# Cross-attention followed by a top-2 mixture of experts plus shared expert

A Trainium2 kernel in raw Bass, and a series of changes to it. Each change is traced through the code, then its result is given.

The kernel projects layer-normed tokens and the raw context batch by batch, runs grouped softmax attention over `NG` head groups, and adds the output projection into `xres`. A second layer norm feeds a router, a shared expert computed in `FC` chunks, and expert blocks that are read from and written to DRAM. Each engine has its own instruction stream, and only explicit semaphores order them; several semaphores start at a non-zero count through `sem_inc`, so first uses pass. The buffers of the projection phase (`PB`) and of the expert phase (`FB`, `EB`) share one SBUF tensor, `work`. The eight PSUM banks are reused phase by phase: transposes, router products, shared expert and expert blocks each take banks by number.

## The inputs

The reference program's inputs, by name, type and shape:

~~~text
x: float32 [4, 512, 256]
ctx_1024: float32 [4, 512, 256]
L0_xattn_Wq: float32 [256, 256]
L0_xattn_bq: float32 [256]
L0_xattn_Wo: float32 [256, 256]
L0_xattn_bo: float32 [256]
L0_ffn_gate_w: float32 [8, 256]
L0_ffn_gate_b: float32 [8]
L0_ffn_w1: float32 [8, 256, 352]
L0_ffn_b1: float32 [8, 352]
L0_ffn_w3: float32 [8, 256, 352]
L0_ffn_b3: float32 [8, 352]
L0_ffn_w2: float32 [8, 352, 256]
L0_ffn_b2: float32 [8, 256]
L0_ffn_sw1: float32 [256, 352]
L0_ffn_sb1: float32 [352]
L0_ffn_sw3: float32 [256, 352]
L0_ffn_sb3: float32 [352]
L0_ffn_sw2: float32 [352, 256]
L0_ffn_sb2: float32 [256]
~~~

## The kernel

This version passes the check below. Parts that the changes do not touch are left out, as marked.

~~~python
from contextlib import ExitStack
import concourse.bass as bass
from concourse import mybir
ALU = mybir.AluOpType
ACT = mybir.ActivationFunctionType
AX_X = mybir.AxisListType.X
F32 = mybir.dt.float32
BF16 = mybir.dt.bfloat16
I32 = mybir.dt.int32
P = 128
EPS = 1e-5
TOP_K = 2
def xattn_moe_kernel(nc, x, ctx_in, wq, bq, wo, bo, gate_wt, gate_b, w1, b1, w3, b3, w2, b2,
                     sw1, sb1, sw3, sb3, sw2, sb2, out):
    B, S, D = x.shape
    T = B * S
    NT = T // P
    TB = S // P
    DK = 16
    H = D // DK
    GH = 4
    NG = H // GH
    KC = D // P
    E, _, F = w1.shape
    FC = -(-F // P)
    FL = F - (FC - 1) * P
    MAX_BLOCKS = (T * TOP_K + E * (P - 1)) // P
    REG = T + P
    SPARE = E * REG
    SPARE_BLOCKS = MAX_BLOCKS - T * TOP_K // P
    assert S == 512 and D == 256 and H == 16 and FL % 32 == 0 and FL < P
    SCALE = float(DK) ** -0.5
# ... lines 33 to 35 left out
    q_dram = nc.dram_tensor("q_parts", (B, 3 * NG, DK, GH * S), BF16).ap()
    k_dram = nc.dram_tensor("k_parts", (B, 3 * NG, DK, GH * S), BF16).ap()
    xs_dram = nc.dram_tensor("slot_rows", (SPARE + SPARE_BLOCKS * P, D), F32).ap()
    os_dram = nc.dram_tensor("block_results", (MAX_BLOCKS * P, D), F32).ap()
    with ExitStack() as stack:
        def sb(name, shape, dt=F32):
            return stack.enter_context(nc.sbuf_tensor(name, shape, dt))
        def sem(name):
            return stack.enter_context(nc.semaphore(name))
# ... lines 45 to 49 left out
        wo_sb = sb("wo_sb", [P, NG, D])
        ident = sb("ident", [P, P])
        ident_b = sb("ident_b", [P, P], BF16)
        stats = sb("stats", [P, TB, 6])
# ... lines 54 to 68 left out
        sb13_sb = sb("sb13_sb", [P, FC, 2])
        gw_sb = sb("gw_sb", [P, KC, E])
        gb_sb = sb("gb_sb", [P, E])
        W13_N, W2_N, B13_N = E * KC * 2 * F, E * FC * D, E * 2 * F
        QK_N, V_N, PR_N, VG_N = NG * GH * S // 2, NT * D, 8 * S, 2 * TB * GH * 32
        arena = sb("arena", [P, max(W13_N + W2_N + B13_N, 2 * QK_N + V_N + PR_N + VG_N)])
        q_st = arena[:, 0:QK_N].bitcast(BF16).rearrange("p (g h s) -> p g h s", g=NG, h=GH)
        k_st = arena[:, QK_N:2 * QK_N].bitcast(BF16).rearrange("p (g h s) -> p g h s", g=NG, h=GH)
        o = 2 * QK_N
        v_all = arena[:, o:o + V_N].rearrange("p (j g d h) -> p j g d h", j=NT, g=NG, h=GH)
        o += V_N
        probs = arena[:, o:o + PR_N].rearrange("p (r s) -> p r s", r=8)
        o += PR_N
        v_grp = arena[:, o:o + VG_N].rearrange("p (r j h d) -> p r j h d", r=2, j=TB, h=GH)
        w13_sb = arena[:, 0:W13_N].rearrange("p (e k f) -> p e k f", e=E, k=KC)
        w2_sb = arena[:, W13_N:W13_N + W2_N].rearrange("p (e c d) -> p e c d", e=E, c=FC)
        b13_sb = arena[:, W13_N + W2_N:W13_N + W2_N + B13_N].rearrange("p (e f) -> p e f", e=E)
        PB = [("cst", 2 * TB * D), ("xT", KC * S), ("cT", KC * S), ("kf", KC * S), ("qf", KC * S),
              ("qparts", 3 * KC * S // 2), ("kparts", 3 * KC * S // 2)]
        FB = [("x2T", KC * T), ("sa", 2 * S), ("sz", 2 * S), ("shT", FC * S),
              ("xb", 2 * D), ("eo", 2 * D)]
        EB = [("xbT", 2 * D), ("ez", 2 * F), ("eh", 2 * F), ("ehT", 2 * FC * P)]
        assert sum(n for _, n in EB) <= KC * (T - S)
        work = sb("work", [P, max(sum(n for _, n in PB), sum(n for _, n in FB))])
        def carve(parts):
            at, got = 0, {}
            for name, n in parts:
                got[name] = work[:, at:at + n]
                at += n
            return got
        pb, fb, eb = carve(PB), carve(FB), carve(EB)
        cst = pb["cst"].rearrange("p (r j d) -> p r j d", r=2, j=TB)
        xT = pb["xT"].rearrange("p (k s) -> p k s", k=KC)
        cT = pb["cT"].rearrange("p (k s) -> p k s", k=KC)
        kf = pb["kf"].rearrange("p (k s) -> p k s", k=KC)
        qf = pb["qf"].rearrange("p (k s) -> p k s", k=KC)
        qparts = pb["qparts"].bitcast(BF16).rearrange("p (t k s) -> p t k s", t=3, k=KC)
        kparts = pb["kparts"].bitcast(BF16).rearrange("p (t k s) -> p t k s", t=3, k=KC)
        x2T = fb["x2T"].rearrange("p (b k s) -> p b k s", b=B, k=KC)
        sh_a = fb["sa"].rearrange("p (r s) -> p r s", r=2)
        sh_z = fb["sz"].rearrange("p (r s) -> p r s", r=2)
        sh_hT = fb["shT"].rearrange("p (c s) -> p c s", c=FC)
        xb = fb["xb"].rearrange("p (r d) -> p r d", r=2)
        xbT = eb["xbT"].rearrange("p (r k s) -> p r k s", r=2, k=KC)
        e_a, e_c = fb["sa"][:, 0:F], fb["sa"][:, F:2 * F]
        e_z = eb["ez"].rearrange("p (r f) -> p r f", r=2)
        e_h = eb["eh"].rearrange("p (r f) -> p r f", r=2)
        e_hT = eb["ehT"].rearrange("p (r c s) -> p r c s", r=2, c=FC)
        e_o = fb["eo"].rearrange("p (r d) -> p r d", r=2)
        gath = fb["x2T"][:, 0:4 * TOP_K * D].rearrange("p (r k d) -> p r k d", r=4, k=TOP_K)
        lg = sb("lg", [P, NT, E])
        lsh = sb("lsh", [P, NT, E])
# ... lines 121 to 153 left out
        ps = stack.enter_context(nc.psum_tensor("ps", [P, 8, 512], F32))
# ... lines 155 to 172 left out
        s_xTp = sem("s_xTp")
        s_cT = sem("s_cT")
        s_xT = sem("s_xT")
        s_kp = sem("s_kp")
        s_qp = sem("s_qp")
        s_kf = sem("s_kf")
        s_qf = sem("s_qf")
        s_vp = sem("s_vp")
        s_v = sem("s_v")
# ... lines 182 to 189 left out
        s_rc = sem("s_rc")
        s_mp = sem("s_mp")
        s_mT = sem("s_mT")
        s_s2 = sem("s_s2")
        s_exp = sem("s_exp")
        s_pv = sem("s_pv")
        s_pvc = sem("s_pvc")
        s_vg = sem("s_vg")
        s_norm = sem("s_norm")
        s_gTp = sem("s_gTp")
        s_gT = sem("s_gT")
        s_gp = sem("s_gp")
        s_gl = sem("s_gl")
        s_lsh = sem("s_lsh")
        s_lex = sem("s_lex")
        s_sel = sem("s_sel")
        s_cnt = sem("s_cnt")
        s_cntc = sem("s_cntc")
        s_slots = sem("s_slots")
        s_fill = sem("s_fill")
        s_blk = sem("s_blk")
        s_place = sem("s_place")
        s_scat = sem("s_scat")
        s_up1 = sem("s_up1")
        s_a1 = sem("s_a1")
# ... lines 215 to 233 left out
        s_out = sem("s_out")
        def loop(eng, lo, hi, body):
            with eng.Fori(lo, hi) as i:
                body(i)
        def pairs(eng, n, body):
            with eng.Fori(0, n // 2) as r:
                for par in range(2):
                    body(2 * r + par, par, r)
        SR = 7 * DK
        PRE = 2 * GH * TB + 1
        PER = NG * (GH * TB + 1)
        BR, BS2, BPV = 0, 3, 7
        def ring_base(b):
            return PRE + PER + (PER + TB) * (b - 1) if not isinstance(b, int) or b else PRE
# ... lines 248 to 257 left out
        def kinds(b, g):
            first, last = isinstance(b, int) and b == 0, isinstance(b, int) and b == B - 1
            return not first, not (last and g >= NG - 2), not (last and g == NG - 1)
        def batch_units(b):
            at, offs = 0, []
            for g in range(NG):
                offs.append(at)
                at += len(step_units(g, *kinds(b, g)))
            return offs, at
        def bank_of(b, k):
            return (ring_base(b if isinstance(b, int) and b == 0 else 1) + k) % 3
        RING_END = ring_base(B - 1) + batch_units(B - 1)[1]
        block = stack.enter_context(nc.Block())
        @block.sync
        def _(sp):
# ... lines 273 to 275 left out
            def load(b, r, n):
                if n:
                    sp.wait_ge(s_cTp, 2 * (b - 1))
                sp.dma_start(cst[:, r, :, :], ctx_v[b]).then_inc(s_c[r], 16)
# ... lines 280 to 297 left out
            for n, bias in enumerate((sb1, sb3)):
                sp.dma_start(sb13_sb[:, 0:FC - 1, n], bias[0:(FC - 1) * P].rearrange("(c p) -> p c", p=P)).then_inc(s_sw, 16)
                sp.dma_start(sb13_sb[0:FL, FC - 1, n:n + 1], bias[(FC - 1) * P:F].rearrange("(p a) -> p a", a=1)).then_inc(s_sw, 16)
            sp.dma_start(gw_sb[:, :, :], gate_wt.rearrange("(k p) e -> p k e", p=P)).then_inc(s_sw, 16)
            sp.dma_start(gb_sb[:, :], gate_b.rearrange("(a e) -> a e", a=1).to_broadcast([P, E])).then_inc(s_sw, 16)
            sp.dma_start(xs_dram[SPARE:SPARE + SPARE_BLOCKS * P, :].rearrange("(n p) d -> p n d", p=P),
                         zrow[:, :].rearrange("p (a d) -> p a d", a=1).to_broadcast([P, SPARE_BLOCKS, D])).then_inc(s_zero, 16)
            def parts_out(b, par, r):
                for ready, parts, dram, s in ((s_ks, kparts, k_dram, s_kd), (s_qs, qparts, q_dram, s_qd)):
                    sp.wait_ge(ready, b + 2)
                    sp.dma_start(dram[b].rearrange("(n g) d (h s) -> (g d h) n s", g=NG // KC, s=S),
                                 parts.rearrange("p t k s -> p (t k) s")).then_inc(s, 16)
# ... lines 310 to 332 left out
            def mrow(b, g, n):
                sp.wait_ge(s_mT, n + 1)
                for part in range(2):
                    sp.dma_start(q_st[SR + part:SR + part + 1, g, :, :],
                                 mT[GH * TB * part:GH * TB * (part + 1), :]).then_inc(s_mrow[g], 16)
            mrow(0, 0, 0)
            def steps(b):
                _, _, _ = kinds(b, 0)
# ... lines 341 to 366 left out
            def first_slot(n):
                return sp.value_load(blkrow[0:1, bass.ds(n, 1)], min_val=0, max_val=SPARE + (SPARE_BLOCKS - 1) * P)
            def rows_in(n, par, at):
                sp.wait_ge(s_xbp, n + 1)
                sp.dma_start(xb[:, par, :], xs_dram[bass.ds(at, P), :]).then_inc(s_xb[par], 16)
            def results_out(n, par):
                sp.wait_ge(s_oe, n + 3)
                sp.dma_start(os_dram.rearrange("(n p) d -> n p d", p=P)[n], e_o[:, par, :]).then_inc(s_os[par], 16)
            AHEAD = 4
# ... lines 376 to 381 left out
            def blocks(n, par, r):
                rows_in(n + AHEAD, par, first_slot(n + AHEAD))
                results_out(n, par)
            NP = (MAX_BLOCKS - AHEAD) // 2 * 2
# ... lines 386 to 395 left out
        def _(pool):
            chain = [0]
            def link(ins):
                chain[0] += 1
                ins.then_inc(s_pool, 1)
                pool.wait_ge(s_pool, chain[0])
            pool.memset(wo_sb[:, :, :], 0.0).then_inc(s_const, 1)
            pool.memset(sw2_sb[:, FC - 1, :], 1.0).then_inc(s_const, 1)
            pool.memset(zrow[:, :], 0.0).then_inc(s_const, 1)
            link(pool.memset(ident[:, :], 0.0))
            link(pool.memset(ident_b[:, :], 0.0))
            link(pool.memset(tri[:, :], 1.0))
            for m in (ident, ident_b):
                pool.affine_select(out=m[:, :], in_=m[:, :], compare_op=ALU.not_equal, fill=1.0, base=0,
                                   pattern=[[-1, P]], channel_multiplier=1).then_inc(s_const, 1)
# ... lines 411 to 424 left out
            def split(b):
                pool.wait_ge(s_kf, 2 * b + 4)
                pool.wait_ge(s_kd, 16 * (b + 1))
                pool.wait_ge(s_pool, 4 + 3 * b)
# ... lines 429 to 438 left out
            def v_group(b, g):
                i = NG * b + g
                if i >= 2:
                    pool.wait_ge(s_pv, TB * (i - 1) + 2)
                pool.tensor_copy(v_grp[:, g % 2, :, :, 0:DK],
                                 v_all[:, TB * b:TB * b + TB, g, :, :].rearrange("p j d h -> p j h d")).then_inc(s_vg, 1)
# ... lines 445 to 454 left out
            pool.wait_ge(s_place, 1)
            pool.wait_ge(s_os[0], 16 * ((MAX_BLOCKS + 1) // 2) + 16)
            pool.wait_ge(s_os[1], 16 * (MAX_BLOCKS // 2) + 16)
            for j in range(NT):
                if j >= 4:
                    pool.wait_ge(s_fin, j - 3)
                for k in range(TOP_K):
                    pool.indirect_dma_start(
                        out=gath[:, j % 4, k, :], out_offset=None, in_=os_dram,
                        in_offset=bass.IndirectOffsetOnAxis(ap=place[:, k, j:j + 1], axis=0)).then_inc(s_g[j % 4], 16)
        @block.scalar
        def _(act):
            for s, n in ((s_cT, 2), (s_xT, 2), (s_kf, 2), (s_qf, 2), (s_exp, 2), (s_gT, 2),
                         (s_xbe, 1), (s_h, 2), (s_hT, 1)):
                act.sem_inc(s, n)
            act.wait_ge(s_bq, 16)
            act.activation(bqs_sb[:, :], bq_sb[:, :], ACT.Copy, scale=SCALE).then_inc(s_act, 1)
            def rstd_guess(n):
                act.wait_ge(s_var, n + 1)
                act.activation(lnv[:, :], var[:, :], ACT.Ln).then_inc(s_act, 1)
                act.wait_ge(s_act, n + 2)
                act.activation(y0[:, :], lnv[:, :], ACT.Exp, scale=-0.5).then_inc(s_y0, 1)
            for n in range(B):
                rstd_guess(n)
            def evac(b):
                act.wait_ge(s_kp, 2 * b + 2)
                for c in range(KC):
                    act.wait_ge(s_cTp, 2 * b + c + 1)
                    act.activation(cT[:, c, :], ps[:, 2 + c, :], ACT.Copy).then_inc(s_cT, 1)
                act.wait_ge(s_qp, 2 * b + 2)
                for c in range(KC):
                    act.wait_ge(s_xTp, 2 * b + c + 1)
                    act.activation(xT[:, c, :], ps[:, c, :], ACT.Copy).then_inc(s_xT, 1)
                act.wait_ge(s_vp, 2 * b + 2)
                act.wait_ge(s_ks, b + 1)
                for c in range(KC):
                    act.wait_ge(s_kp, 2 * b + c + 3)
                    act.activation(kf[:, c, :], ps[:, 6 + c, :], ACT.Identity, bias=bq_sb[:, c:c + 1]).then_inc(s_kf, 1)
                act.wait_ge(s_qs, b + 1)
                for c in range(KC):
                    act.wait_ge(s_qp, 2 * b + c + 3)
                    act.activation(qf[:, c, :], ps[:, 4 + c, :], ACT.Identity, bias=bqs_sb[:, c:c + 1],
                                   scale=SCALE).then_inc(s_qf, 1)
            act.wait_ge(s_act, 1)
            loop(act, 0, B, evac)
            def exps(i):
                for t in range(TB):
                    act.wait_ge(s_pv, TB * i + t + 1)
                    for q in range(2):
                        act.wait_ge(s_s2, 2 * TB * i + 2 * t + q + 1)
                        r = 4 * (t % 2) + 2 * q
                        act.activation(probs[:, r:r + 2, :], ps[:, BS2 + 2 * q:BS2 + 2 * q + 2, :],
                                       ACT.Exp).then_inc(s_exp, 1)
            act.wait_ge(s_v, 2 + 2 * B)
            for i in range(NG):
                exps(i)
            def exps_and_guess(b):
                for g in range(NG):
                    exps(NG * b + g)
                    if g == 1:
                        rstd_guess(B - 1 + b)
            loop(act, 1, B, exps_and_guess)
            def x2T_evac(b, bank):
                for c in range(KC):
                    act.wait_ge(s_gTp, 2 * b + c + 1)
                    act.activation(x2T[:, b, c, :], ps[:, bank + c, :], ACT.Copy).then_inc(s_gT, 1)
            def exp_logits(part, lo, hi):
                act.wait_ge(s_lsh, part + 1)
                act.activation(lex[:, lo:hi, :], lsh[:, lo:hi, :], ACT.Exp).then_inc(s_lex, 1)
            def sh_first(b, c):
                rows = P if c < FC - 1 else FL
                act.wait_ge(s_up1, FC * b + c + 1)
                act.activation(sh_a[0:rows, c % 2, :], ps[0:rows, 2 * (c % 2), :], ACT.Identity,
                               bias=sb13_sb[0:rows, c, 0:1]).then_inc(s_a1, 1)
            def sh_silu(b, c):
                rows = P if c < FC - 1 else FL
                act.wait_ge(s_z1, FC * b + c + 1)
                if c == 0:
                    act.wait_ge(s_dn1, 4 * b + 4)
                act.activation(sh_hT[0:rows, c, :], sh_z[0:rows, c % 2, :], ACT.Silu).then_inc(s_h1, 1)
            def shared(b):
                sh_first(b, 0)
                sh_first(b, 1)
                sh_silu(b, 0)
                sh_first(b, 2)
                sh_silu(b, 1)
                sh_silu(b, 2)
            x2T_evac(0, 3)
            x2T_evac(1, 3)
            rstd_guess(2 * B - 1)
            for b in range(2, B - 1):
                x2T_evac(b, 3)
            exp_logits(0, 0, NT - TB)
            sh_first(0, 0)
            x2T_evac(B - 1, 4)
            sh_first(0, 1)
            sh_silu(0, 0)
            sh_first(0, 2)
            sh_silu(0, 1)
            sh_silu(0, 2)
            exp_logits(1, NT - TB, NT)
            for b in range(1, B - 1):
                shared(b)
            def x_evac(n, par):
                act.wait_ge(s_xbp, n + 3)
                act.wait_ge(s_up, n + 1)
                act.activation(xbT[:, par, :, :], ps[:, 0, 0:D].rearrange("p (k s) -> p k s", k=KC),
                               ACT.Copy).then_inc(s_xbe, 1)
            def h_make(n, par):
                act.wait_ge(s_z, n + 1)
                act.wait_ge(s_hp, n + 1)
                act.activation(e_h[:, par, :], e_z[:, par, :], ACT.Silu).then_inc(s_h, 1)
            def h_evac(n, par):
                act.wait_ge(s_hp, n + 3)
                act.wait_ge(s_o, n + 1)
                act.activation(e_hT[:, par, 0:FC - 1, :],
                               ps[:, 5, 0:(FC - 1) * P].rearrange("p (c s) -> p c s", c=FC - 1), ACT.Copy)
                act.activation(e_hT[0:FL, par, FC - 1, :], ps[0:FL, 5, (FC - 1) * P:FC * P], ACT.Copy).then_inc(s_hT, 1)
            x_evac(0, 0)
            x_evac(1, 1)
            h_make(0, 0)
            def blocks(n, par, r):
                h_evac(n, par)
                x_evac(n + 2, par)
                h_make(n + 1, 1 - par)
            NP = (MAX_BLOCKS - 2) // 2 * 2
# ... lines 581 to 589 left out
        def _(dve):
# ... lines 591 to 595 left out
            N_LN = 2 * TB + 4
            def norm_stats(n, b):
                for j in range(TB):
                    dve.bn_stats(stats[:, j, :], xres[:, TB * b + j, :]).then_inc(s_ln, 1)
            def norm_means(n):
                for j in range(TB):
                    dve.bn_aggr(mv[:, j, :], stats[:, j, :]).then_inc(s_ln, 1)
            def norm_var(n):
                dve.wait_ge(s_ln, N_LN * n + 2 * TB)
                dve.tensor_scalar_add(var[:, :], mv[:, :, 1], EPS).then_inc(s_var, 1)
# ... lines 606 to 616 left out
            def norm_apply(n, b):
                dve.wait_ge(s_ln, N_LN * (n + 1))
                for j in range(TB):
                    ins = dve.tensor_scalar(xn[:, TB * b + j, :], xres[:, TB * b + j, :], mv[:, j, 0:1],
                                            rstd[:, j:j + 1], ALU.subtract, ALU.mult)
                ins.then_inc(s_xn, 1)
            def layer_norm(n, b):
                norm_stats(n, b)
                dve.wait_ge(s_ln, N_LN * n + TB)
                norm_means(n)
                norm_var(n)
                norm_rstd(n)
                norm_apply(n, b)
# ... lines 630 to 635 left out
            def project(b):
# ... lines 637 to 640 left out
                c0 = 3 * b
                dve.wait_ge(s_qf, 2 * b + 4)
                dve.wait_ge(s_qd, 16 * (b + 1))
                dve.tensor_copy(qparts[:, 0, :, :], qf[:, :, :]).then_inc(s_dve, 1)
# ... lines 645 to 652 left out
            STEP = GH * TB + 1 + 3
            A0 = at[0]
            def scores_tile(n, bank, u, par):
                dve.wait_ge(s_rp, n + 1)
                dve.tensor_reduce(nmax[:, par, u:u + 1], ps[:, BR + bank, :], AX_X, ALU.max, negate=True).then_inc(s_rc, 1)
            def max_parts(n, par, last_unit, c0):
                dve.wait_ge(s_rc, 3 + last_unit + 1)
                dve.wait_ge(s_rp, last_unit + 1)
                dve.tensor_copy(mparts[:, 0, :], nmax[:, par, :]).then_inc(s_dve, 1)
                dve.wait_ge(s_dve, c0 + 1)
                dve.tensor_tensor(mparts[:, 1, :], nmax[:, par, :], mparts[:, 0, :], ALU.subtract).then_inc(s_mp, 1)
            def max_rows(n, bank, after):
                dve.wait_ge(s_rp, n + 1)
                after()
                dve.tensor_copy(mT[:, :], ps[0:2 * GH * TB, BR + bank, 0:P // 2].bitcast(BF16)).then_inc(s_mT, 1)
                dve.wait_ge(s_mT, 1)
            def outputs_copy(i):
                dve.wait_ge(s_pv, 2 + TB * i + TB)
                dve.transpose(tA[:, :, :].rearrange("p a b -> p (a b)"), ps[:, BPV, :]).then_inc(s_pvc, 1)
            def outputs_rsum(i, c0):
                dve.wait_ge(s_pvc, i + 2)
                dve.reciprocal(rsum[:, :], tA[:, :, DK]).then_inc(s_dve, 1)
            def outputs_scale(i, c0):
                dve.wait_ge(s_dve, c0 + 1)
                dve.tensor_tensor(tB[:, :, 0:DK], tA[:, :, 0:DK],
                                  rsum[:, :].rearrange("p (a b) -> p a b", b=1).to_broadcast([P, S // 32, DK]),
                                  ALU.mult).then_inc(s_dve, 1)
            def outputs_back(i, g, c0):
                dve.wait_ge(s_dve, c0 + 2)
                dve.transpose(aT[:, g, :], tB[:, :, :].rearrange("p a b -> p (a b)")).then_inc(s_norm, 1)
            def normalise(i, g, c0):
                outputs_copy(i)
                outputs_rsum(i, c0)
                outputs_scale(i, c0)
                outputs_back(i, g, c0)
            def x_one(n, bank, tile, k):
                dve.wait_ge(s_rp, n + 1)
                dve.tensor_tensor(xres[:, tile, :], ps[:, BR + bank, 0:D], xres[:, tile, :], ALU.add).then_inc(s_rc, 1)
            dve.wait_ge(s_const, 12)
            for n in range(2):
# ... lines 693 to 703 left out
            def steps(b):
                offs, total = batch_units(b)
                rb = ring_base(b)
                for g in range(NG):
# ... lines 708 to 714 left out
                    for k, (kind, u) in enumerate(units):
                        n = rb + offs[g] + k
                        bank = bank_of(b, offs[g] + k)
                        if kind == "s1":
                            if u == 0:
# ... lines 720 to 722 left out
                            if g == 1 and with_wo and u == 10:
                                dve.wait_ge(s_ln, N_LN * (B - 1 + b) + TB)
                            scores_tile(n, bank, u, g % 2)
                            if u == 4 and not first_step:
                                outputs_copy(i - 1)
# ... lines 728 to 744 left out
                        elif kind == "m":
                            max_rows(n, bank, lambda: dve.wait_ge(s_mrow[g], 32 * (b + 1)))
                            dve.wait_ge(s_mT, i + 2)
                            dve.sem_inc(s_rc, 1)
                        else:
                            x_one(n, bank, TB * (b - 1) + u, k)
                    if g == 2 and with_wo and not with_s1:
                        norm_rstd(B - 1 + b)
# ... lines 753 to 755 left out
                        max_parts(i + 2, g % 2, rb + offs[g] + s1_last, c0 + 2)
            steps(0)
            loop(dve, 1, B - 1, steps)
            steps(B - 1)
            normalise(NG * B - 1, NG - 1, A1 + 3 * (NG * B) - 4)
            for j in range(TB):
                x_one(RING_END + j, (bank_of(1, 0) + (RING_END - ring_base(1)) + j) % 3, TB * (B - 1) + j, j)
            A2 = A1 + 3 * NG * B - 4 + 2
            dve.wait_ge(s_rc, 3 + RING_END + TB)
            layer_norm(2 * B - 1, B - 1)
            c = [A2]
            def logits(lo, hi, bank):
                dve.wait_ge(s_gp, hi)
                dve.tensor_copy(lg[:, TB * lo:TB * hi, :],
                                ps[:, bank, 0:TB * E * (hi - lo)].rearrange("p (j e) -> p j e", e=E)).then_inc(s_gl, 1)
            def sh_product(b, c):
                n = FC * b + c
                rows = P if c < FC - 1 else FL
                dve.wait_ge(s_a1, n + 1)
                if n >= 2:
                    dve.wait_ge(s_h1, n - 1)
                dve.scalar_tensor_tensor(sh_z[0:rows, c % 2, :], ps[0:rows, 2 * (c % 2) + 1, :],
                                         sb13_sb[0:rows, c, 1:2], sh_a[0:rows, c % 2, :],
                                         ALU.add, ALU.mult).then_inc(s_z1, 1)
            def sh_add(b, half):
                tile = TB * b + 2 * half
                dve.wait_ge(s_dn1, 4 * b + 2 * half + 6)
                dve.tensor_tensor(xres[:, tile:tile + 2, :],
                                  ps[:, 6 + half, :].rearrange("p (j d) -> p j d", j=2),
                                  xres[:, tile:tile + 2, :], ALU.add).then_inc(s_y1, 1)
            def link(ins):
                c[0] += 1
                ins.then_inc(s_dve, 1)
                dve.wait_ge(s_dve, c[0])
            def over_e(v, n):
                return v.rearrange("p (j a) -> p j a", a=1).to_broadcast([P, n, E])
            def over_j(v, n):
                return v.rearrange("p (a e) -> p a e", a=1).to_broadcast([P, n, E])
            def choose(part, lo, hi):
                n, js = hi - lo, slice(lo, hi)
                link(dve.reduce_max(rt1[:, js], lg[:, js, :], axis=AX_X))
                dve.tensor_tensor(lsh[:, js, :], lg[:, js, :], over_e(rt1[:, js], n), ALU.subtract).then_inc(s_lsh, 1)
                dve.wait_ge(s_lex, part + 1)
                link(dve.reduce_sum(rt1[:, js], lex[:, js, :], axis=AX_X))
                link(dve.reciprocal(rt2[:, js], rt1[:, js]))
                link(dve.tensor_tensor(sco[:, js, :], lex[:, js, :], over_e(rt2[:, js], n), ALU.mult))
                link(dve.tensor_tensor(bia[:, js, :], sco[:, js, :], over_j(gb_sb[:, :], n), ALU.add))
                for k in range(TOP_K):
                    link(dve.reduce_max(rt1[:, js], bia[:, js, :], axis=AX_X))
                    link(dve.tensor_tensor(cand[:, js, :], bia[:, js, :], over_e(rt1[:, js], n), ALU.is_equal))
                    link(dve.tensor_tensor(cand[:, js, :], cand[:, js, :], over_j(iota_e[:, :], n), ALU.mult))
                    link(dve.tensor_reduce(rt2[:, js], cand[:, js, :], AX_X, ALU.min))
                    link(dve.tensor_tensor(oneh[:, k, js, :], over_j(iota_e[:, :], n), over_e(rt2[:, js], n), ALU.is_equal))
                    if k + 1 < TOP_K:
                        link(dve.scalar_tensor_tensor(bia[:, js, :], oneh[:, k, js, :], -3.0e38, bia[:, js, :],
                                                      ALU.mult, ALU.add))
                dve.tensor_tensor(selb[:, js, :], oneh[:, 0, js, :], oneh[:, 1, js, :], ALU.add).then_inc(s_sel, 1)
            def weights(lo, hi):
                js = slice(lo, hi)
                for k in range(TOP_K):
                    link(dve.tensor_tensor(cand[:, js, :], sco[:, js, :], oneh[:, k, js, :], ALU.mult))
                    link(dve.reduce_sum(rw[:, k, js], cand[:, js, :], axis=AX_X))
            def places():
                link(dve.scalar_tensor_tensor(shift[:, :], bend[:, 0:E], float(P), iota_r[:, :], ALU.mult, ALU.subtract))
                link(dve.tensor_tensor(cand[:, :, :], cnt[:, 0, :, :], cum[:, 0:NT, :], ALU.add))
                link(dve.tensor_tensor(cand[:, :, :], cand[:, :, :], over_j(shift[:, :], NT), ALU.add))
                for k in range(TOP_K):
                    link(dve.tensor_tensor(lsh[:, :, :], cand[:, :, :], oneh[:, k, :, :], ALU.mult))
                    link(dve.reduce_sum(slotf[:, k, :], lsh[:, :, :], axis=AX_X))
                dve.tensor_copy(place[:, :, :], slotf[:, :, :]).then_inc(s_place, 1)
            def take_counts(part, lo, hi):
                dve.wait_ge(s_cnt, part + 1)
                n = hi - lo
                dve.tensor_copy(cnt[:, :, lo:hi, :], ps[:, 7, 0:2 * n * E].rearrange(
                    "p (a j e) -> p a j e", a=2, j=n)).then_inc(s_cntc, 1)
                dve.wait_ge(s_cntc, part + 1)
            def slots(lo, hi):
                js = slice(lo, hi)
                for j in range(lo, hi):
                    link(dve.tensor_tensor(cum[:, j + 1, :], cnt[:, 1, j, :], cum[:, j, :], ALU.add))
                link(dve.tensor_tensor(cand[:, js, :], cnt[:, 0, js, :], cum[:, js, :], ALU.add))
                for k in range(TOP_K):
                    link(dve.tensor_tensor(lsh[:, js, :], cand[:, js, :], oneh[:, k, js, :], ALU.mult))
                    link(dve.reduce_sum(slotf[:, k, js], lsh[:, js, :], axis=AX_X))
                dve.tensor_copy(slot[:, :, js], slotf[:, :, js]).then_inc(s_slots, 1)
            def block_table():
# ... lines 842 to 862 left out
                dve.tensor_copy(blkrow[:, :], rowf[:, :]).then_inc(s_blk, 1)
            logits(0, B - 1, 6)
            dve.wait_ge(s_gl, 1)
            dve.wait_ge(s_sw, 16 * 11)
            choose(0, 0, NT - TB)
            sh_product(0, 0)
            link(dve.memset(sh_hT[96:128, FC - 1, :], 1.0))
            link(dve.memset(bend[:, 0:1], 0.0))
            link(dve.tensor_copy(cum[:, 0, :], iota_r[:, :]))
            sh_product(0, 1)
            take_counts(0, 0, NT - TB)
            slots(0, NT - TB)
            logits(B - 1, B, 4)
            sh_product(0, 2)
            dve.wait_ge(s_gl, 2)
            choose(1, NT - TB, NT)
            sh_add(0, 0)
            sh_add(0, 1)
            sh_product(1, 0)
            sh_product(1, 1)
            take_counts(1, NT - TB, NT)
            slots(NT - TB, NT)
            sh_product(1, 2)
            block_table()
            sh_add(1, 0)
# ... lines 888 to 912 left out
            def results(n, par, r):
                dve.wait_ge(s_o, n + 3)
                dve.wait_ge(s_os[par], 16 * r + 16)
                dve.tensor_copy(e_o[:, par, :], ps[:, 6 + par, 0:D]).then_inc(s_oe, 1)
            blocks(0, 0)
            def pair(n, par, r):
                blocks(n + 1, 1 - par)
                results(n, par, r)
            NP = (MAX_BLOCKS - 1) // 2 * 2
# ... lines 922 to 927 left out
            def combine(j):
                dve.wait_ge(s_g[j % 4], 32 * (j // 4) + 32)
                dve.scalar_tensor_tensor(xres[:, j, :], gath[:, j % 4, 0, :], rw[:, 0, j:j + 1], xres[:, j, :],
                                         ALU.mult, ALU.add).then_inc(s_dve, 1)
                dve.wait_ge(s_dve, A4 + j + 1)
                dve.scalar_tensor_tensor(xres[:, j, :], gath[:, j % 4, 1, :], rw[:, 1, j:j + 1], xres[:, j, :],
                                         ALU.mult, ALU.add).then_inc(s_fin, 1)
# ... lines 935 to 943 left out
        def _(pe):
# ... lines 945 to 949 left out
            def project(b, par, r):
                pe.wait_ge(s_c[par], 16 * r + 16)
                pe.wait_ge(s_v, 2 * b + 2)
                for c in range(KC):
                    for j in range(TB):
                        ins = pe.transpose(ps[:, 2 + c, P * j:P * j + P], cst[:, par, j, P * c:P * c + P], ident[:, :])
                    ins.then_inc(s_cTp, 1)
                pe.wait_ge(s_xn, b + 1)
                pe.wait_ge(s_xT, 2 * b + 2)
                for c in range(KC):
                    for j in range(TB):
                        ins = pe.transpose(ps[:, c, P * j:P * j + P], xn_tile(b, j, c), ident[:, :])
                    ins.then_inc(s_xTp, 1)
                pe.wait_ge(s_cT, 2 * b + 4)
                pe.wait_ge(s_kf, 2 * b + 2)
                for c in range(KC):
                    for k in range(KC):
                        ins = pe.matmul(ps[:, 6 + c, :], wq_sb[:, k, P * c:P * c + P], cT[:, k, :],
                                        start=(k == 0), stop=(k == KC - 1))
                    ins.then_inc(s_kp, 1)
                pe.wait_ge(s_xT, 2 * b + 4)
                pe.wait_ge(s_qf, 2 * b + 2)
                for c in range(KC):
                    for k in range(KC):
                        ins = pe.matmul(ps[:, 4 + c, :], wq_sb[:, k, P * c:P * c + P], xT[:, k, :],
                                        start=(k == 0), stop=(k == KC - 1))
                    ins.then_inc(s_qp, 1)
                pe.wait_ge(s_kf, 2 * b + 4)
                for j in range(TB):
                    for c in range(KC):
# ... lines 980 to 983 left out
            def xn_tile(b, j, c):
                return xn[:, TB * b + j, P * c:P * c + P]
            for b in range(B):
                project(b, b % 2, b // 2)
            pe.wait_ge(s_v, 2 + 2 * B)
            pe.wait_ge(s_qf, 2 + 2 * B)
            pe.wait_ge(s_ones, 3)
            def scores_for_max(n, bank, slot_, u):
                j, c = u // TB, u % TB
                pe.wait_ge(s_rc, n + 1)
                pe.matmul(ps[:, BR + bank, :], q_st[0:SR, slot_, j, P * c:P * c + P], k_st[0:SR, slot_, j, :],
                          start=True, stop=True).then_inc(s_rp, 1)
            def maxima(n, bank, i):
                pe.wait_ge(s_rc, n + 1)
                pe.wait_ge(s_mp, i + 1)
                pe.transpose(ps[0:2 * GH * TB, BR + bank, 0:P // 2].bitcast(BF16),
                             mparts[:, :, :].rearrange("p a b -> p (a b)"), ident_b[:, :]).then_inc(s_rp, 1)
            def out_projection(n, bank, j):
                pe.wait_ge(s_rc, n + 1)
                for g in range(NG):
                    ins = pe.matmul(ps[:, BR + bank, 0:D], aT[:, g, P * j:P * j + P], wo_sb[:, g, :],
                                    start=(g == 0), stop=(g == NG - 1))
                ins.then_inc(s_rp, 1)
            def weighted_sum(i, g, t):
                pe.wait_ge(s_exp, 2 + 2 * TB * i + 2 * t + 2)
                if t == 0:
                    pe.wait_ge(s_pvc, i + 1)
# ... lines 1011 to 1022 left out
            def steps(b):
                offs, total = batch_units(b)
                rb = ring_base(b)
                for g in range(NG):
# ... lines 1027 to 1033 left out
                    for t in range(TB):
                        for q in range(2):
                            pe.wait_ge(s_exp, 2 * TB * i + 2 * t + q + 1)
                            for j in (2 * q, 2 * q + 1):
                                ins = pe.matmul(ps[:, BS2 + j, :], k_st[0:SR + 2, g, j, P * t:P * t + P],
# ... lines 1039 to 1060 left out
            weighted_sum(NG * B - 1, NG - 1, TB - 1)
            pe.wait_ge(s_exp, 2 + 2 * TB * NG * B)
            pe.wait_ge(s_sw, 16 * 11)
            def router_transpose(b, bank):
                pe.wait_ge(s_xn, B + b + 1)
                pe.wait_ge(s_gT, 2 * b + 2)
                for c in range(KC):
                    for j in range(TB):
                        ins = pe.transpose(ps[:, bank + c, P * j:P * j + P], xn_tile(b, j, c), ident[:, :])
                    ins.then_inc(s_gTp, 1)
            def router_product(b, bank):
                pe.wait_ge(s_gT, 2 * b + 4)
                for j in range(TB):
                    at = E * (TB * b + j if b < B - 1 else j)
                    for k in range(KC):
                        ins = pe.matmul(ps[:, bank, at:at + E], x2T[:, b, k, P * j:P * j + P], gw_sb[:, k, :],
                                        start=(k == 0), stop=(k == KC - 1))
                ins.then_inc(s_gp, 1)
            def counts(part, lo, hi):
                pe.wait_ge(s_sel, part + 1)
                pe.wait_ge(s_y1, 2 * part + 1)
                sel = selb[:, lo:hi, :].rearrange("p j e -> p (j e)")
                n = (hi - lo) * E
                pe.matmul(ps[:, 7, 0:n], tri[:, :], sel, start=True, stop=True)
                pe.matmul(ps[:, 7, n:2 * n], ones_b[:, :], sel, start=True, stop=True).then_inc(s_cnt, 1)
            def sh_up(b, c):
                n = FC * b + c
                rows = P if c < FC - 1 else FL
                if n >= 2:
                    pe.wait_ge(s_z1, n - 1)
                for half in range(2):
                    for k in range(KC):
                        ins = pe.matmul(ps[0:rows, 2 * (c % 2) + half, :],
                                        sw13_sb[:, k, F * half + P * c:F * half + P * c + rows],
                                        x2T[:, b, k, :], start=(k == 0), stop=(k == KC - 1))
                ins.then_inc(s_up1, 1)
            def sh_down(b):
                pe.wait_ge(s_h1, FC * b + FC)
                pe.wait_ge(s_y1, 2 * b + 1)
                for j in range(TB):
                    for c in range(FC):
                        rows = P if c < FC - 1 else FL + 1
                        ins = pe.matmul(ps[:, 6 + j // 2, D * (j % 2):D * (j % 2) + D], sh_hT[0:rows, c, P * j:P * j + P],
                                        sw2_sb[0:rows, c, :], start=(c == 0), stop=(c == FC - 1))
                    ins.then_inc(s_dn1, 1)
            for b in range(B - 1):
                router_transpose(b, 3)
                router_product(b, 6)
                if b == 0:
                    pe.wait_ge(s_norm, NG * B)
                    for j in range(TB):
                        out_projection(RING_END + j, (bank_of(1, 0) + (RING_END - ring_base(1)) + j) % 3, j)
            pe.wait_ge(s_rc, 3 + RING_END + TB)
            sh_up(0, 0)
            router_transpose(B - 1, 4)
            sh_up(0, 1)
            router_product(B - 1, 4)
            counts(0, 0, NT - TB)
            sh_up(0, 2)
            pe.wait_ge(s_gl, 1)
            pe.wait_ge(s_cntc, 1)
            sh_down(0)
            sh_up(1, 0)
            sh_up(1, 1)
            counts(1, NT - TB, NT)
            sh_up(1, 2)
            pe.wait_ge(s_cntc, 2)
            sh_down(1)
            for b in range(2, B - 1):
                for c in range(FC):
                    sh_up(b, c)
                sh_down(b)
# ... lines 1133 to 1137 left out
            def expert_of(n):
                return pe.value_load(blk[0:1, bass.ds(n, 1)], min_val=0, max_val=E - 1)
            def x_transpose(n, par, r):
                pe.wait_ge(s_xb[par], 16 * r + 16)
                pe.wait_ge(s_xbe, n + 1)
                for k in range(KC):
                    ins = pe.transpose(ps[:, 0, P * k:P * k + P], xb[:, par, P * k:P * k + P], ident[:, :])
                ins.then_inc(s_xbp, 1)
            def up(n, par, half, ex):
                if half == 0:
                    pe.wait_ge(s_xbe, n + 2)
                    pe.wait_ge(s_upc, n + 1)
                for k in range(KC):
                    ins = pe.matmul(ps[:, 1 + 2 * par + half, 0:F], xbT[:, par, k, :],
                                    w13_sb[:, ex, k, F * half:F * half + F], start=(k == 0), stop=(k == KC - 1))
                ins.then_inc((s_upa, s_up)[half], 1)
            def h_transpose(n, par):
                pe.wait_ge(s_h, n + 3)
                pe.wait_ge(s_hT, n + 1)
                for c in range(FC):
                    rows = P if c < FC - 1 else FL
                    ins = pe.transpose(ps[0:rows, 5, P * c:P * c + P], e_h[:, par, P * c:P * c + rows], ident[:, :])
                ins.then_inc(s_hp, 1)
            def down(n, par, ex):
# ... lines 1162 to 1183 left out
            NP = (MAX_BLOCKS - 2) // 2 * 2
# ... lines 1185 to 1193 left out
_NAMES = ["x", "ctx_1024", "L0_xattn_Wq", "L0_xattn_bq", "L0_xattn_Wo", "L0_xattn_bo", "L0_ffn_gate_w",
          "L0_ffn_gate_b", "L0_ffn_w1", "L0_ffn_b1", "L0_ffn_w3", "L0_ffn_b3", "L0_ffn_w2", "L0_ffn_b2",
          "L0_ffn_sw1", "L0_ffn_sb1", "L0_ffn_sw3", "L0_ffn_sb3", "L0_ffn_sw2", "L0_ffn_sb2"]
def kernel(**inputs):
# ... lines 1198 to 1203 left out
    for name in _NAMES:
# ... lines 1205 to 1211 left out
        args.append(nc.dram_tensor(f"in_{name}", a.shape, _mybir.dt.from_np(a.dtype), kind="ExternalInput").ap())
    shape = inputs["x"].shape
    out = nc.dram_tensor("out_x", shape, _mybir.dt.float32, kind="ExternalOutput").ap()
# ... lines 1215 to 1218 left out
~~~

## The check

Each version is built for the chip and then run in the instruction-level simulator with its race detector on. The run must end, and the outputs must be finite and agree with the reference within bounds. A version can fail by a data race (a PSUM bank conflict among them), a semaphore race, a deadlock, NaN or inf, wrong values, a read of memory that it has not written, or a refusal by the build. The simulator fills memory that was never written with NaN and refuses most reads of bytes that still belong to an earlier tile.

## Change 1, to the kernel above

~~~diff
--- before.py
+++ after.py
@@ -512,7 +512,7 @@
                 for g in range(NG):
                     exps(NG * b + g)
                     if g == 1:
-                        rstd_guess(B - 1 + b)
+                        rstd_guess(1 + b)
             loop(act, 1, B, exps_and_guess)
             def x2T_evac(b, bank):
                 for c in range(KC):
@@ -541,7 +541,7 @@
                 sh_silu(b, 2)
             x2T_evac(0, 3)
             x2T_evac(1, 3)
-            rstd_guess(2 * B - 1)
+            rstd_guess(1 + B)
             for b in range(2, B - 1):
                 x2T_evac(b, 3)
             exp_logits(0, 0, NT - TB)
~~~

The change renumbers the later `rstd_guess` calls on the scalar engine, from `B - 1 + b` to `1 + b` in `exps_and_guess` and from `2 * B - 1` to `1 + B` after it. Two things are to be checked: whether each `s_var` wait still holds the `Ln` until its own `norm_var` has written `var`, and whether each `s_act` wait still covers the `Ln` that writes `lnv` before `Exp` reads it.

`norm_var(n)` writes `var` and adds one to `s_var`, so the `var` of norm `n` is written when `s_var` reaches `n + 1`. In step `b` the vector engine handles norm `B - 1 + b`, as `dve.wait_ge(s_ln, N_LN * (B - 1 + b) + TB)` shows. `x2T_evac(0, 3)`, `x2T_evac(1, 3)` and `x2T_evac(B - 1, 4)` name three batches, so `B` is at least 3.

At `b = 1` the call is now `rstd_guess(2)`, which waits for `s_var >= 3`. The first loop ended with `rstd_guess(B - 1)`, which already saw `s_var >= B`. The wait passes at once. `norm_var(B)` raises `s_var` to `B + 1`, and the waits in `exps` name only `s_pv` and `s_s2`, which count tensor-engine products that take nothing from norm `B`. The `Ln` therefore reads `var` with nothing placing it behind that write: a race on `var`.

Before this call `s_act` stands at `1 + B`, from the `bqs_sb` activation and `B` earlier `Ln`s. The wait for `n + 2 = 4` is met without the new `Ln`, so `Exp` is also free to read `lnv` early. That second fault lies behind the `Ln` in program order, so the read of `var` breaks first.

Verdict: it fails with a data race.

Result: the version failed with a data race.

~~~text
RaceCondition: Single-core race (core 0)
READ(var) without proper synchronization with prior op WRITE(var) which is DVE instruction #273, but this READ is only synchronized with DVE instructions through #265.
Prior Instruction I-2189 : DVE TensorScalarPtr wait:S[s_ln]>=R[DVE_tmp_2186] out=[dt.float32@var_set:[[4, 128], [1, 4]]] in=[dt.float32@mv_set+1:[[8, 128], [2, 4]], 0.00001] op0=AluOpType.add reverse0=False op1=AluOpType.bypass reverse1=False apply_transpose=False is_tensor_scalar_addr=False is_scalar_tensor_tensor=False is_tensor_tensor_scan=False negate_second_output=False  update:S[s_var]++1
Current Instruction I-1215 : ACT Activation wait:S[s_var]>=R[Activation_tmp_1212] out=[dt.float32@lnv_set:[[4, 128], [1, 4]]] in=[dt.float32@var_set:[[4, 128], [1, 4]], 0, 1, 0] func=ActivationFunctionType.Ln  update:S[s_act]++1
~~~

## Change 2, to the kernel above

~~~diff
--- before.py
+++ after.py
@@ -85,7 +85,7 @@
         b13_sb = arena[:, W13_N + W2_N:W13_N + W2_N + B13_N].rearrange("p (e f) -> p e f", e=E)
         PB = [("cst", 2 * TB * D), ("xT", KC * S), ("cT", KC * S), ("kf", KC * S), ("qf", KC * S),
               ("qparts", 3 * KC * S // 2), ("kparts", 3 * KC * S // 2)]
-        FB = [("x2T", KC * T), ("sa", 2 * S), ("sz", 2 * S), ("shT", FC * S),
+        FB = [("x2T", KC * T), ("lgT", S), ("sa", 2 * S), ("sz", 2 * S), ("shT", FC * S),
               ("xb", 2 * D), ("eo", 2 * D)]
         EB = [("xbT", 2 * D), ("ez", 2 * F), ("eh", 2 * F), ("ehT", 2 * FC * P)]
         assert sum(n for _, n in EB) <= KC * (T - S)
@@ -105,6 +105,7 @@
         qparts = pb["qparts"].bitcast(BF16).rearrange("p (t k s) -> p t k s", t=3, k=KC)
         kparts = pb["kparts"].bitcast(BF16).rearrange("p (t k s) -> p t k s", t=3, k=KC)
         x2T = fb["x2T"].rearrange("p (b k s) -> p b k s", b=B, k=KC)
+        lgT = fb["lgT"]
         sh_a = fb["sa"].rearrange("p (r s) -> p r s", r=2)
         sh_z = fb["sz"].rearrange("p (r s) -> p r s", r=2)
         sh_hT = fb["shT"].rearrange("p (c s) -> p c s", c=FC)
@@ -199,6 +200,8 @@
         s_gTp = sem("s_gTp")
         s_gT = sem("s_gT")
         s_gp = sem("s_gp")
+        s_ge = sem("s_ge")
+        s_glp = sem("s_glp")
         s_gl = sem("s_gl")
         s_lsh = sem("s_lsh")
         s_lex = sem("s_lex")
@@ -464,7 +467,7 @@
                         in_offset=bass.IndirectOffsetOnAxis(ap=place[:, k, j:j + 1], axis=0)).then_inc(s_g[j % 4], 16)
         @block.scalar
         def _(act):
-            for s, n in ((s_cT, 2), (s_xT, 2), (s_kf, 2), (s_qf, 2), (s_exp, 2), (s_gT, 2),
+            for s, n in ((s_cT, 2), (s_xT, 2), (s_kf, 2), (s_qf, 2), (s_exp, 2), (s_gT, 2), (s_ge, 1),
                          (s_xbe, 1), (s_h, 2), (s_hT, 1)):
                 act.sem_inc(s, n)
             act.wait_ge(s_bq, 16)
@@ -518,6 +521,11 @@
                 for c in range(KC):
                     act.wait_ge(s_gTp, 2 * b + c + 1)
                     act.activation(x2T[:, b, c, :], ps[:, bank + c, :], ACT.Copy).then_inc(s_gT, 1)
+            def logits_evac(b, bank):
+                act.wait_ge(s_gp, b + 1)
+                if b:
+                    act.wait_ge(s_glp, b)
+                act.activation(lgT[0:E, :], ps[0:E, bank, :], ACT.Copy).then_inc(s_ge, 1)
             def exp_logits(part, lo, hi):
                 act.wait_ge(s_lsh, part + 1)
                 act.activation(lex[:, lo:hi, :], lsh[:, lo:hi, :], ACT.Exp).then_inc(s_lex, 1)
@@ -540,14 +548,18 @@
                 sh_silu(b, 1)
                 sh_silu(b, 2)
             x2T_evac(0, 3)
+            logits_evac(0, 5)
             x2T_evac(1, 3)
             rstd_guess(2 * B - 1)
+            logits_evac(1, 5)
             for b in range(2, B - 1):
                 x2T_evac(b, 3)
+                logits_evac(b, 5)
             exp_logits(0, 0, NT - TB)
             sh_first(0, 0)
             x2T_evac(B - 1, 4)
             sh_first(0, 1)
+            logits_evac(B - 1, 4)
             sh_silu(0, 0)
             sh_first(0, 2)
             sh_silu(0, 1)
@@ -765,7 +777,7 @@
             layer_norm(2 * B - 1, B - 1)
             c = [A2]
             def logits(lo, hi, bank):
-                dve.wait_ge(s_gp, hi)
+                dve.wait_ge(s_glp, hi)
                 dve.tensor_copy(lg[:, TB * lo:TB * hi, :],
                                 ps[:, bank, 0:TB * E * (hi - lo)].rearrange("p (j e) -> p j e", e=E)).then_inc(s_gl, 1)
             def sh_product(b, c):
@@ -872,7 +884,7 @@
             sh_product(0, 1)
             take_counts(0, 0, NT - TB)
             slots(0, NT - TB)
-            logits(B - 1, B, 4)
+            logits(B - 1, B, 5)
             sh_product(0, 2)
             dve.wait_ge(s_gl, 2)
             choose(1, NT - TB, NT)
@@ -1070,12 +1082,17 @@
                     ins.then_inc(s_gTp, 1)
             def router_product(b, bank):
                 pe.wait_ge(s_gT, 2 * b + 4)
+                pe.wait_ge(s_ge, b + 1)
+                for k in range(KC):
+                    ins = pe.matmul(ps[0:E, bank, :], gw_sb[:, k, :], x2T[:, b, k, :],
+                                    start=(k == 0), stop=(k == KC - 1))
+                ins.then_inc(s_gp, 1)
+            def router_by_token(b, bank):
+                pe.wait_ge(s_ge, b + 2)
                 for j in range(TB):
                     at = E * (TB * b + j if b < B - 1 else j)
-                    for k in range(KC):
-                        ins = pe.matmul(ps[:, bank, at:at + E], x2T[:, b, k, P * j:P * j + P], gw_sb[:, k, :],
-                                        start=(k == 0), stop=(k == KC - 1))
-                ins.then_inc(s_gp, 1)
+                    ins = pe.transpose(ps[:, bank, at:at + E], lgT[0:E, P * j:P * j + P], ident[0:E, 0:E])
+                ins.then_inc(s_glp, 1)
             def counts(part, lo, hi):
                 pe.wait_ge(s_sel, part + 1)
                 pe.wait_ge(s_y1, 2 * part + 1)
@@ -1105,7 +1122,8 @@
                     ins.then_inc(s_dn1, 1)
             for b in range(B - 1):
                 router_transpose(b, 3)
-                router_product(b, 6)
+                router_product(b, 5)
+                router_by_token(b, 6)
                 if b == 0:
                     pe.wait_ge(s_norm, NG * B)
                     for j in range(TB):
@@ -1117,6 +1135,7 @@
             router_product(B - 1, 4)
             counts(0, 0, NT - TB)
             sh_up(0, 2)
+            router_by_token(B - 1, 5)
             pe.wait_ge(s_gl, 1)
             pe.wait_ge(s_cntc, 1)
             sh_down(0)
~~~

The change computes the router logits expert-major, evacuates them to a new buffer `lgT`, and transposes them back per token before `logits` copies them. Two things are to be checked: whether the `s_gp`, `s_ge` and `s_glp` waits order every reuse of `lgT` and PSUM banks 4, 5 and 6 without a cycle, and whether `lgT` and the buffers shifted behind it in `work` overlap nothing still live.

`s_ge` starts at 1 and `logits_evac(b, ...)` brings it to `b + 2`. `router_product` waits for `b + 1`, so the previous logits have left their bank; `router_by_token` waits for `b + 2`, so `lgT` is full. `logits_evac` waits for `s_glp >= b`, raised on the last transpose; matmuls complete in program order (the Trainium skill, "TensorE: Matmul & The Clock Gate"). `router_product(B - 1, 4)` waits for `s_gT >= 2 * B + 2`, so banks 4 and 5 are evacuated before both are refilled. `router_transpose(B - 1, 4)` itself writes bank 5 after `router_by_token(B - 2, 6)`, whose `s_ge >= B` put the last `logits_evac` of that bank behind it. `logits` reads banks 6 and 5 at `s_glp` of `B - 1` and `B`, and `sh_down(0)` rewrites bank 6 behind `s_gl >= 1`. `up` rewrites bank 4 and `h_transpose` bank 5 behind `counts(1, ...)`, whose `s_sel >= 2` follows the last copy. `rstd_guess(2 * B - 1)`, ahead of `logits_evac(1, 5)`, needs nothing from the tensor engine later than `out_projection`, issued at `b == 0`. No wait closes a circle.

`lgT` begins at element `1024 * B`, behind `x2T`, and `carve` keeps parts disjoint. `EB` ends within `KC * (T - S)`, below it. `PB` parts serve the projections, and `FB` writes come behind `pe.wait_ge(s_exp, 2 + 2 * TB * NG * B)`, when every batch's projections are over.

Verdict: it passes the check.

Result: the version passed the check.

## Change 3, on top of change 2

~~~diff
--- before.py
+++ after.py
@@ -559,7 +559,6 @@
             sh_first(0, 0)
             x2T_evac(B - 1, 4)
             sh_first(0, 1)
-            logits_evac(B - 1, 4)
             sh_silu(0, 0)
             sh_first(0, 2)
             sh_silu(0, 1)
@@ -777,7 +776,7 @@
             layer_norm(2 * B - 1, B - 1)
             c = [A2]
             def logits(lo, hi, bank):
-                dve.wait_ge(s_glp, hi)
+                dve.wait_ge(s_gp, hi)
                 dve.tensor_copy(lg[:, TB * lo:TB * hi, :],
                                 ps[:, bank, 0:TB * E * (hi - lo)].rearrange("p (j e) -> p j e", e=E)).then_inc(s_gl, 1)
             def sh_product(b, c):
~~~

The change removes the scalar engine's `logits_evac(B - 1, 4)` and makes `logits` on the vector engine wait on `s_gp` instead of `s_glp`. Two things are to be checked: whether `s_ge` still reaches the count that `router_by_token(B - 1, 5)` waits for, and whether reaching `hi` on `s_gp` implies that the token-major logits are already in the bank `logits` reads.

`act.sem_inc` starts `s_ge` at 1. The remaining `logits_evac` calls cover batches 0 to `B - 2` and leave it at `B`. `router_by_token(B - 1, 5)` waits for `B + 1`, which nothing raises, so the tensor engine would stop there for good.

An earlier access breaks first. `s_gp` is raised by `router_product(b, 5)`, which writes the expert-major rows `ps[0:E, 5, :]`. The token-major columns of bank 6 come one stage later, from `router_by_token(b, 6)`, which raises `s_glp`. `logits(0, B - 1, 6)` now starts at `s_gp >= B - 1`, given by the product of batch `B - 2`. `router_by_token(B - 2, 6)` is still to come, held only by `s_ge >= B` from the scalar engine.

So the vector engine reads bank 6 on 128 partitions, and the tensor engine writes that bank from column `E * TB * (B - 2)`, with no semaphore between them. The Trainium skill, "PSUM — Partial Sum Buffer", calls two engines on one bank and quadrant at once a collision. This transpose precedes `router_by_token(B - 1, 5)` in program order, so the race is met before the deadlock.

Verdict: it fails with a data race.

Result: the version failed with a data race.

~~~text
PsumBankConflict: PSUM bank conflict (core 0): PE WRITE(ps) and the earlier DVE READ(ps) both use PSUM bank 6, partitions 0-31, and nothing orders them: the earlier instruction is DVE instruction #548 and engine PE is only synchronized with DVE instructions through #539. Two engines may not access one 2048-byte PSUM bank within the same 32-partition quadrant at the same time, reads included and whether or not their bytes overlap (here partitions 0-127 on DVE and 0-127 on PE): the bank is one single-ported RAM per partition and the hardware does not arbitrate. On trn2 the NEFF runs to completion and NRT reports TRAINIUM_NC_ERROR_TYPE_PSUM_COLLISION (NRT_EXEC_COMPLETED_WITH_ERR, code 1004), a colliding read can return corrupted data and a colliding Activation or DVE write is mostly dropped; measured for every pairing of a PE write, an Activation read or write and a DVE read or write in one block, clean across quadrants and across banks. Order the two with a semaphore wait, or put them on different banks. (neuron-cc's scheduler fences such pairs, in a pass concourse does not run; Tile serializes the accesses to each PSUM bank.)
[cut]
~~~

## Change 4, to the kernel above

~~~diff
--- before.py
+++ after.py
@@ -872,7 +872,7 @@
             sh_product(0, 1)
             take_counts(0, 0, NT - TB)
             slots(0, NT - TB)
-            logits(B - 1, B, 4)
+            logits(B - 1, B, 5)
             sh_product(0, 2)
             dve.wait_ge(s_gl, 2)
             choose(1, NT - TB, NT)
~~~

The change makes the vector engine's last `logits` call copy from PSUM bank 5 instead of bank 4. Two things are to be checked: whether bank 5 holds the last batch's router logits in columns `0:TB * E` when the copy runs, and whether the `s_gp` wait orders that copy against every other access to bank 5.

`router_transpose(B - 1, 4)` writes `ps[:, bank + c, ...]` for `c` of 0 and 1, so bank 5 receives features 128 to 255 of the last batch, with features on partitions and tokens in columns. `router_product(B - 1, 4)` then writes its logits to `ps[:, bank, at:at + E]` with `bank` 4 and `at = E * j`: columns `0:TB * E` of bank 4. No router product writes bank 5. The copy therefore puts normalised activations into `lg[:, TB * (B - 1):TB * B, :]`, indexed by feature where tokens belong.

The order is clean. `router_product` waits for `s_gT >= 2 * B + 2`, so the scalar engine's `x2T_evac(B - 1, 4)` has read bank 5 before `s_gp` reaches `B`, and the copy waits for `B`. The next writer, `h_transpose`, comes behind `counts(1, ...)`, whose `s_sel >= 2` follows the copy.

Nothing stops the program, and the copied numbers are finite. `choose(1, NT - TB, NT)` takes its softmax, its top two experts and their weights from them, so the last batch's tokens go to the wrong experts and the output has wrong values.

Verdict: it gives wrong values.

Result: the version gave wrong values.

~~~text
output 0 (4, 512, 256): relative error 4.985e-01 (under 2e-2 is asked for); farthest at (3, 443, 47): 18.111366271972656 for -53.10919189453125
~~~

## Change 5, on top of change 2

~~~diff
--- before.py
+++ after.py
@@ -884,7 +884,7 @@
             sh_product(0, 1)
             take_counts(0, 0, NT - TB)
             slots(0, NT - TB)
-            logits(B - 1, B, 5)
+            logits(B - 1, B, 4)
             sh_product(0, 2)
             dve.wait_ge(s_gl, 2)
             choose(1, NT - TB, NT)
~~~

The change makes the vector engine's last `logits` call copy from PSUM bank 4 instead of bank 5. Two things are to be checked: whether the `s_glp` wait orders the copy against the other accesses to bank 4, and whether bank 4 holds the last batch's logits with tokens on partitions and experts in columns when the copy into `lg` runs.

The copy waits for `s_glp >= B`, raised by `router_by_token(B - 1, 5)`. That call waited for `s_ge >= B + 1`, so `logits_evac(B - 1, 4)`, the scalar engine's read of bank 4, is over. `sh_up` uses banks 0 to 3. The next writer of bank 4 is `up` with `1 + 2 * par + half`, behind `counts(1, ...)`, whose `s_sel >= 2` follows the copy. Bank 4 is accessed in order, without a race.

The contents are another matter. `router_transpose(B - 1, 4)` filled all 128 partitions of bank 4 with transposed activations. `router_product(B - 1, 4)` then wrote only `ps[0:E, bank, :]`, experts on partitions and tokens in columns; the partitions from `E` up keep the activations. The token-major form goes to `ps[:, bank, at:at + E]` with `bank` 5.

The copy of columns `0:TB * E` thus puts, for each partition below `E`, one expert's logits for many tokens into `lg`, and features everywhere else. All of it is finite. `choose(1, NT - TB, NT)` selects experts and weights from it, so the last batch is routed wrongly and the output carries wrong values.

Verdict: it gives wrong values.

Result: the version gave wrong values.

~~~text
output 0 (4, 512, 256): relative error 5.008e-01 (under 2e-2 is asked for); farthest at (3, 443, 47): 13.436484336853027 for -53.10919189453125
~~~
